# A change to a kernel

A Trainium2 kernel in Tile. Each change is traced through the code before it is run; then its result is given, and at the end why.

## The inputs

The reference program's inputs, by name, type and shape:

~~~text
L0_attn_x: float32 [8, 1024, 256]
L0_attn_w_qkv: float32 [768, 256]
L0_attn_w_proj: float32 [256, 256]
L0_attn_b_proj: float32 [256]
L0_ffn_gate_w: float32 [16, 256]
L0_ffn_gate_b: float32 [16]
L0_ffn_We1: float32 [16, 256, 128]
L0_ffn_be1: float32 [16, 128]
L0_ffn_We2: float32 [16, 128, 256]
L0_ffn_be2: float32 [16, 256]
L0_ffn_We3: float32 [16, 256, 128]
L0_ffn_be3: float32 [16, 128]
L0_ffn_ws1: float32 [256, 256]
L0_ffn_bs1: float32 [256]
L0_ffn_ws2: float32 [256, 256]
L0_ffn_bs2: float32 [256]
L0_ffn_ws3: float32 [256, 256]
L0_ffn_bs3: float32 [256]
~~~

## The kernel

This version passes the check below. Parts that the changes do not touch are left out, as marked.

~~~python
from contextlib import ExitStack
import concourse.bass as bass
import concourse.tile as tile
from concourse import mybir
from concourse.ap import dram_disjoint_views
from concourse.masks import make_identity
from concourse._compat import with_exitstack
F32 = mybir.dt.float32
I32 = mybir.dt.int32
BF16 = mybir.dt.bfloat16
U32 = mybir.dt.uint32
AF = mybir.ActivationFunctionType
ALU = mybir.AluOpType
AX = mybir.AxisListType
PSUM = bass.MemoryType.PSUM
P = 128
BIG = 3.0e38
LN_EPS = 1e-5
ATTN_EPS = 1.1920928955078125e-07
@with_exitstack
def macaron_kernel(
    ctx: ExitStack,
    tc: tile.TileContext,
    x: bass.AP,
    w_qkT: bass.AP,
    w_v: bass.AP,
    w_projT: bass.AP,
    b_proj: bass.AP,
    gate_wT: bass.AP,
    gate_b: bass.AP,
    wexp: bass.AP,
    be2: bass.AP,
    ws1: bass.AP,
    ws2: bass.AP,
    ws3: bass.AP,
    bs2: bass.AP,
    bcol: bass.AP,
    out: bass.AP,
):
    nc = tc.nc
    B, N, D = x.shape
    E = wexp.shape[1]
    WROW = wexp.shape[2]
    HD = 16
    H = D // HD
    NT = N // P
    NC = D // P
    NS = ws1.shape[1] // P
    TB = 512
    TPB = TB // P
    NB = N // TB
    NG = 4
    EPG = E // NG
    T = B * N
    K = 2
    RB = 256
# ... lines 57 to 68 stand in the diff
    ps_h = ctx.enter_context(tc.tile_pool(name="ps_h", bufs=2, space=PSUM))
    ps_y = ctx.enter_context(tc.tile_pool(name="ps_y", bufs=2, space=PSUM))
# ... lines 71 to 81 stand in the diff
        for i in range(pieces):
            nc.sync.dma_start(
                out=xt[:, i * n : (i + 1) * n, :], in_=src[:, i * n : (i + 1) * n, :]
            )
        return xt
    xs = {0: load_x(0, x_v[0], 4)}
    gwT = wp.tile([P, NC, E], F32, name="gwT")
# ... lines 89 to 94 stand in the diff
    ws3_sb = wp.tile([P, NC, NS * P], F32, name="ws3_sb")
    ws2_sb = wp.tile([P, NS, D], F32, name="ws2_sb")
    nc.scalar.dma_start(out=ws1_sb[:], in_=ws1.rearrange("(c p) i -> p c i", p=P))
    nc.scalar.dma_start(out=ws3_sb[:], in_=ws3.rearrange("(c p) i -> p c i", p=P))
    nc.scalar.dma_start(out=ws2_sb[:], in_=ws2.rearrange("(s p) d -> p s d", p=P))
    hb2 = const.tile([P, D], F32, name="hb2")
    nc.sync.dma_start(out=hb2[:], in_=bs2.partition_broadcast(P))
# ... lines 102 to 110 stand in the diff
    def load_late_weights():
# ... lines 112 to 118 stand in the diff
    ident = const.tile([P, P], F32, name="ident")
# ... lines 120 to 130 stand in the diff
        out=headmask[:], in_=headmask[:], pattern=[[-HD, P // HD], [0, HD]],
        compare_op=ALU.is_ge, fill=0.0, base=0, channel_multiplier=1,
    )
    nc.gpsimd.affine_select(
        out=headmask[:], in_=headmask[:], pattern=[[HD, P // HD], [0, HD]],
        compare_op=ALU.is_ge, fill=0.0, base=HD - 1, channel_multiplier=-1,
    )
    mask2d = headmask.rearrange("p h d -> p (h d)")
    ones = const.tile([P, P], F32, name="ones")
    nc.gpsimd.memset(ones[:], 1.0)
    nlow = const.tile([P, P], F32, name="nlow")
    nc.gpsimd.memset(nlow[:], -1.0)
    nc.gpsimd.affine_select(
        out=nlow[:], in_=nlow[:], pattern=[[-1, P]], compare_op=ALU.is_ge, fill=0.0,
        base=0, channel_multiplier=1,
    )
# ... lines 147 to 195 stand in the diff
        )
        nc.vector.tensor_tensor(
            oh, oh, rev[:, E - n : E].unsqueeze(1).to_broadcast([P, NT, n]), ALU.mult
        )
        nc.vector.tensor_reduce(mx[:], oh, axis=AX.X, op=ALU.max)
# ... lines 201 to 230 stand in the diff
        nc.vector.tensor_tensor(
            pr[:], pg[:], sm[:].unsqueeze(2).to_broadcast([P, NT, E]), ALU.subtract
        )
        nc.scalar.activation(pr[:], pr[:], AF.Exp)
        nc.vector.tensor_reduce(sm[:], pr[:], axis=AX.X, op=ALU.add)
        nc.vector.reciprocal(sm[:], sm[:])
# ... lines 237 to 242 stand in the diff
        )
        pairs = sc.rearrange("p j (q two) -> p (j q) two", two=2)
        npair = NT * E // 2
        hi = rp.tile([P, npair], F32, tag="hi", name=f"hi_{name}")
# ... lines 247 to 251 left out
        gs = rp.tile([P, NT, NG], F32, tag="gs", name=f"gs_{name}")
        g2 = rp.tile([P, NT * NG], F32, tag="g2", name=f"g2_{name}")
        l2 = rp.tile([P, NT * NG], F32, tag="l2", name=f"l2_{name}")
        gsv = gs.rearrange("p j g -> p (j g)")
        nc.vector.tensor_tensor(l2[:], lv[:, :, 0], lv[:, :, 1], ALU.max)
        nc.vector.tensor_tensor(g2[:], hv[:, :, 0], hv[:, :, 1], ALU.min)
# ... lines 258 to 277 stand in the diff
            sel.rearrange("p e j -> p j e"), oh[:, :, 0, :], oh[:, :, 1, :], ALU.add
        )
        nc.vector.tensor_tensor_scan(
            cum.rearrange("p e j -> p (e j)"), scanm.rearrange("p e j -> p (e j)"),
            sel.rearrange("p e j -> p (e j)"), 0.0, ALU.mult, ALU.add,
        )
        pr_ = ps_m.tile([P, E * NT + E], F32, tag="m", name=f"prk_{name}")
        nc.tensor.matmul(
            pr_[:, 0 : E * NT], nlow[:], sel.rearrange("p e j -> p (e j)"),
            start=True, stop=False,
        )
        nc.tensor.matmul(
            pr_[:, 0 : E * NT], ones[:], cum.rearrange("p e j -> p (e j)"),
            start=False, stop=True,
        )
# ... lines 293 to 338 stand in the diff
                min_val=0, max_val=E * CAP - RB,
                skip_runtime_bounds_check_because="counts of rows are at most all tokens",
            )
            for e in range(e0, e0 + VL):
# ... lines 343 to 425 stand in the diff
            pt = ps_m.tile([P, NC, RB], F32, tag="m", name=f"pxg_{which}_{i}")
            for s in range(NR):
                for c in range(NC):
                    nc.tensor.transpose(
                        pt[:, c, s * P : (s + 1) * P], xg[:, s, c * P : (c + 1) * P], ident[:]
                    )
            xgT = mid.tile([P, NC, RB], F32, tag="u2", name=f"xgT_{which}_{i}", bufs=3)
            nc.scalar.copy(xgT[:], pt[:])
            p1 = ps_h.tile([P, RB], F32, tag="p1", name=f"q1_{which}_{i}")
            p3 = ps_h.tile([P, RB], F32, tag="p3", name=f"q3_{which}_{i}")
            for pt_, o in ((p1, 0), (p3, NC * P)):
                for c in range(NC):
                    nc.tensor.matmul(
                        pt_[:], wc[:, o + c * P : o + (c + 1) * P], xgT[:, c, :],
                        start=(c == 0), stop=(c == NC - 1),
                    )
            h = mid.tile([P, RB], F32, tag="hb", name=f"hb_{which}_{i}", bufs=2)
            o = 2 * NC * P + D
            nc.scalar.activation(h[:], p1[:], AF.Silu, bias=wc[:, o : o + 1])
# ... lines 445 to 479 stand in the diff
                p3 = ps_h.tile([P, TB], F32, tag="p3", name=f"p3_{name}_{nb}_{s}")
# ... lines 481 to 487 stand in the diff
                nc.scalar.activation(h[:], p1[:], AF.Silu, bias=bc[:, s : s + 1])
                nc.vector.scalar_tensor_tensor(
                    h[:], p3[:], bc[:, NS + s : NS + s + 1], h[:], ALU.add, ALU.mult
                )
                hs.append(h)
                yield
            for t0 in range(0, TPB, 2):
                py = ps_y.tile([P, 2, D], F32, tag="y", name=f"py_{name}_{nb}_{t0}")
                for t in (t0, t0 + 1):
                    for s in range(NS):
                        nc.tensor.matmul(
                            py[:, t - t0, :], hs[s][:, t * P : (t + 1) * P], ws2_sb[:, s, :],
                            start=(s == 0), stop=(s == NS - 1),
                        )
                j = nb * TPB + t0
                nc.vector.scalar_tensor_tensor(
# ... lines 504 to 577 stand in the diff
            for c in range(NC):
                nc.tensor.matmul(
                    pcx[:], wv_sb[:, c, c2 * P : (c2 + 1) * P],
                    gs[:, c, c2 * P : (c2 + 1) * P], start=(c == 0), stop=(c == NC - 1),
                )
            nc.vector.tensor_tensor(cm[:, c2, :], pcx[:], mask2d, ALU.mult)
        mm = big.tile([P, NC, D], F32, tag="wc", name=f"mm_{b}", bufs=2)
        for c2 in range(NC):
            pm = ps_y.tile([P, D], F32, tag="y", name=f"pm_{b}_{c2}")
# ... lines 587 to 670 stand in the diff
    import concourse.bacc as _bacc
    from concourse.bass_utils import run_bass_kernel_spmd as _run
    a = {k: _np.asarray(v) for k, v in inputs.items()}
    f = lambda n: a["L0_ffn_" + n]
    E, NS = f("be1").shape[0], f("bs1").shape[0] // P
    D = f("We1").shape[1]
    by_chunk = lambda w: w.reshape(E, D // P, P, P).transpose(2, 0, 1, 3).reshape(P, E, -1)
    wexp = _np.concatenate(
        [
            by_chunk(f("We1")), by_chunk(f("We3")), f("We2").transpose(1, 0, 2),
            f("be1").T[:, :, None], f("be3").T[:, :, None],
        ],
        axis=2,
    )
    bcol = _np.concatenate([f("bs1").reshape(NS, P).T, f("bs3").reshape(NS, P).T], axis=1)
    w_qkv = a["L0_attn_w_qkv"]
    given = {
        "x": a["L0_attn_x"],
        "w_qkT": w_qkv[: 2 * D].T,
        "w_v": w_qkv[2 * D :].T,
        "w_projT": a["L0_attn_w_proj"].T,
        "b_proj": a["L0_attn_b_proj"],
        "gate_wT": f("gate_w").T,
        "gate_b": f("gate_b"),
        "wexp": wexp,
        "be2": f("be2"),
# ... lines 697 to 704 left out
    for name, v in given.items():
        v = _np.ascontiguousarray(v)
        arrays[f"in_{name}_dram"] = v
        args.append(
            nc.dram_tensor(
                f"in_{name}_dram", v.shape, mybir.dt.from_np(v.dtype), kind="ExternalInput"
            ).ap()
        )
    args.append(nc.dram_tensor("out_0_dram", _SHAPE, F32, kind="ExternalOutput").ap())
# ... lines 714 to 717 left out
~~~

## The check

Each version is built for the chip and then run in the instruction-level simulator with its race detector on. The run must end, and the outputs must be finite and agree with the reference within bounds. A version can fail by a data race, a semaphore race, a deadlock, NaN or inf, wrong values, a read of memory that it has not written, or a refusal by the build. The simulator fills memory that was never written with NaN and refuses most reads of bytes that still belong to an earlier tile. Tile gives a tile its slot at its first write; tiles of one tag take their slots in the order in which the code first writes them, while other ready work may be reordered; a deadlock over slots is found when the kernel is built.

## Change 1, to the kernel above

~~~diff
--- before.py
+++ after.py
@@ -57,12 +57,15 @@
     NR = RB // P
     NBLK = (K * T) // RB + E - 1
     CAP = T + RB
+    DR = D + 8
+    SKIP = 1 << 24
+    HT = TPB
     VL = 8
     NBP = -(-NBLK // VL) * VL
     MB = T // RB
     const = ctx.enter_context(tc.tile_pool(name="const", bufs=1))
     wp = ctx.enter_context(tc.tile_pool(name="weights", bufs=1))
-    xpool = ctx.enter_context(tc.tile_pool(name="xres", bufs=3))
+    xpool = ctx.enter_context(tc.tile_pool(name="xres", bufs=4))
     big = ctx.enter_context(tc.tile_pool(name="big", bufs=3))
     mid = ctx.enter_context(tc.tile_pool(name="mid", bufs=3))
     rp = ctx.enter_context(tc.tile_pool(name="route", bufs=1))
@@ -71,11 +74,13 @@
     ps_m = ctx.enter_context(tc.tile_pool(name="ps_m", bufs=2, space=PSUM))
     x_v = x.rearrange("b (p j) d -> b p j d", p=P)
     out_v = out.rearrange("b (p j) d -> b p j d", p=P)
-    xs_d = tc.dram_tile([E * CAP, D], F32, name="xs_d")
-    ys_d = tc.dram_tile([NBLK * RB, D], F32, name="ys_d")
+    xs_d = tc.dram_tile([E * CAP + RB, DR], F32, name="xs_d")
+    xs_views = dram_disjoint_views(xs_d, B * NT * K + E + 1)
+    ys_d = tc.dram_tile([K * T, D], F32, name="ys_d")
+    ys_views = dram_disjoint_views(ys_d, NBLK * NR)
+    ys_v = ys_d.rearrange("(k b p j) d -> k b p j d", k=K, b=B, p=P)
     xk_d = [tc.dram_tile([P, NT, D], F32, name=f"xk_{b}") for b in range(B)]
-    xt_d = [tc.dram_tile([P, NC, N], F32, name=f"xt_{b}") for b in range(B)]
-    xs_views = dram_disjoint_views(xs_d, B * NT * K + E)
+    xt_d = [tc.dram_tile([NB, P, NC, TB], F32, name=f"xt_{b}") for b in range(B)]
     def load_x(b, src, pieces=1):
         xt = xpool.tile([P, NT, D], F32, tag="x", name=f"x_{b}")
         n = NT // pieces
@@ -89,6 +94,7 @@
     nc.sync.dma_start(out=gwT[:], in_=gate_wT.rearrange("(c p) e -> p c e", p=P))
     gb = const.tile([P, E], F32, name="gb")
     nc.sync.dma_start(out=gb[:], in_=gate_b.partition_broadcast(P))
+    xs[1] = load_x(1, x_v[1], 2)
     bc = const.tile([P, 2 * NS], F32, name="bc")
     nc.sync.dma_start(out=bc[:], in_=bcol)
     ws1_sb = wp.tile([P, NC, NS * P], F32, name="ws1_sb")
@@ -102,9 +108,7 @@
     nc.vector.tensor_scalar(hb2[:], hb2[:], 0.5, None, ALU.mult)
     bpj = const.tile([P, D], F32, name="bpj")
     nc.sync.dma_start(out=bpj[:], in_=b_proj.partition_broadcast(P))
-    xs[1] = load_x(1, x_v[1])
     wall = wp.tile([P, E, WROW], F32, name="wall")
-    b2all = wp.tile([P, E, D], F32, name="b2all")
     wqk_sb = wp.tile([P, NC, 2 * D], F32, name="wqk_sb")
     wv_sb = wp.tile([P, NC, D], F32, name="wv_sb")
     wproj_sb = wp.tile([P, NC, D], F32, name="wproj_sb")
@@ -112,7 +116,6 @@
         for g in range(4):
             es = slice(g * E // 4, (g + 1) * E // 4)
             nc.sync.dma_start(out=wall[:, es, :], in_=wexp[:, es, :])
-            nc.sync.dma_start(out=b2all[:, es, :], in_=be2[es].partition_broadcast(P))
         nc.sync.dma_start(out=wqk_sb[:], in_=w_qkT.rearrange("(c p) f -> p c f", p=P))
         nc.sync.dma_start(out=wv_sb[:], in_=w_v.rearrange("(c p) f -> p c f", p=P))
         nc.sync.dma_start(out=wproj_sb[:], in_=w_projT.rearrange("(c p) f -> p c f", p=P))
@@ -120,11 +123,24 @@
     make_identity(nc, ident[:])
     eps_ln = const.tile([P, 1], F32, name="eps_ln")
     nc.gpsimd.memset(eps_ln[:], LN_EPS)
-    rev = const.tile([P, E], F32, name="rev")
-    eoff = const.tile([P, E], F32, name="eoff")
-    for e in range(E):
-        nc.gpsimd.memset(rev[:, e : e + 1], float(E - e))
-        nc.gpsimd.memset(eoff[:, e : e + 1], float(e * CAP))
+    def ramp(n, first, step, name):
+        t = const.tile([P, n], F32, name=name)
+        nc.gpsimd.iota(
+            t[:], pattern=[[step, n]], base=first, channel_multiplier=0,
+            allow_small_or_imprecise_dtypes=True,
+        )
+        return t
+    rev = ramp(E, E, -1, "rev")
+    eoff = ramp(E, 0, CAP, "eoff")
+    iblk = ramp(NBP, 0, 1, "iblk")
+    imb = ramp(MB, 0, RB, "imb")
+    gm1 = ramp(NG, -1, 1, "gm1")
+    before = const.tile([P, NG, NG], F32, name="before")
+    nc.gpsimd.memset(before[:], 1.0)
+    nc.gpsimd.affine_select(
+        out=before[:], in_=before[:], pattern=[[-1, NG], [1, NG]],
+        compare_op=ALU.is_gt, fill=0.0, base=0, channel_multiplier=0,
+    )
     headmask = const.tile([P, P // HD, HD], F32, name="headmask")
     nc.gpsimd.memset(headmask[:], 1.0)
     nc.gpsimd.affine_select(
@@ -147,49 +163,48 @@
     scanm = const.tile([P, E, NT], F32, name="scanm")
     nc.gpsimd.memset(scanm[:], 1.0)
     nc.gpsimd.memset(scanm[:, :, 0:1], 0.0)
-    iblk = const.tile([P, NBP], F32, name="iblk")
-    nc.gpsimd.iota(
-        iblk[:], pattern=[[1, NBP]], base=0, channel_multiplier=0,
-        allow_small_or_imprecise_dtypes=True,
-    )
-    imb = const.tile([P, MB], F32, name="imb")
-    nc.gpsimd.iota(
-        imb[:], pattern=[[RB, MB]], base=0, channel_multiplier=0,
-        allow_small_or_imprecise_dtypes=True,
-    )
-    def layernorm(xt, name):
+    def half(tag, shape, name, dtype=F32):
+        bufs = {"xn": 8, "xnT": 6, "k": 2}[tag]
+        return big.tile(shape, dtype, tag=tag, name=name, bufs=bufs)
+    def layernorm(xt, name, res, width):
         mv = rp.tile([P, NT, 2], F32, tag="mv", name=f"mv_{name}", bufs=2)
         for j in range(NT):
             st = rp.tile([P, 6], F32, tag="st", name=f"st_{name}_{j}", bufs=4)
             nc.vector.bn_stats(out=st[:], in_=xt[:, j, :])
             nc.vector.bn_aggr(out=mv[:, j, :], in_=st[:])
+            if j % 2:
+                yield
         rstd = rp.tile([P, NT], F32, tag="rstd", name=f"rstd_{name}", bufs=2)
         nc.scalar.activation(rstd[:], mv[:, :, 1], AF.Sqrt, bias=eps_ln[:])
         nc.vector.reciprocal(rstd[:], rstd[:])
         nmr = rp.tile([P, NT], F32, tag="nmr", name=f"nmr_{name}", bufs=2)
         nc.vector.scalar_tensor_tensor(nmr[:], mv[:, :, 0], -1.0, rstd[:], ALU.mult, ALU.mult)
-        xn = big.tile([P, NT, D], F32, tag="xn", name=f"xn_{name}", bufs=2)
-        for j in range(NT):
-            nc.scalar.activation(
-                xn[:, j, :], xt[:, j, :], AF.Identity, bias=nmr[:, j : j + 1],
-                scale=rstd[:, j : j + 1],
-            )
-        return xn
-    def transposed(xn, name):
-        xnT = big.tile([P, NC, N], F32, tag="xnT", name=f"xnT_{name}", bufs=3)
         for nb in range(NB):
+            xn = half("xn", [P, HT, width], f"xn_{name}_{nb}")
+            for t in range(HT):
+                j = nb * HT + t
+                nc.scalar.activation(
+                    xn[:, t, 0:D], xt[:, j, :], AF.Identity, bias=nmr[:, j : j + 1],
+                    scale=rstd[:, j : j + 1],
+                )
+            res.append(xn)
+            yield
+    def transposed(xns, name, res):
+        for nb, xn in enumerate(xns):
+            xnT = half("xnT", [P, NC, TB], f"xnT_{name}_{nb}")
             for c in range(NC):
                 pt = ps_m.tile([P, TPB, P], F32, tag="m", name=f"pt_{name}_{nb}_{c}")
                 for t in range(TPB):
                     nc.tensor.transpose(
-                        pt[:, t, :], xn[:, nb * TPB + t, c * P : (c + 1) * P], ident[:]
+                        pt[:, t, :], xn[:, t, c * P : (c + 1) * P], ident[:]
                     )
-                nc.scalar.copy(
-                    xnT[:, c, nb * TB : (nb + 1) * TB], pt.rearrange("p t n -> p (t n)")
-                )
-        return xnT
+                nc.scalar.copy(xnT[:, c, :], pt.rearrange("p t n -> p (t n)"))
+            res.append(xnT)
+            yield
+    def tile_of(halves, c, j):
+        return halves[j // HT][:, c, (j % HT) * P : (j % HT + 1) * P]
     def pick_first_max(vals, n, name, oh):
-        mx = rp.tile([P, NT], F32, tag=f"mx{n}", name=f"mx_{name}")
+        mx = rp.tile([P, NT], F32, tag="mx", name=f"mx_{name}")
         nc.vector.tensor_reduce(mx[:], vals, axis=AX.X, op=ALU.max)
         nc.vector.tensor_tensor(
             oh, vals, mx[:].unsqueeze(2).to_broadcast([P, NT, n]), ALU.is_equal
@@ -201,30 +216,20 @@
         nc.vector.tensor_tensor(
             oh, oh, mx[:].unsqueeze(2).to_broadcast([P, NT, n]), ALU.is_equal
         )
-    def pick_top2(vals, n, name, oh1, oh2):
-        pick_first_max(vals, n, f"{name}a", oh1)
-        rest = rp.tile([P, NT, n], F32, tag=f"rest{n}", name=f"rest_{name}")
-        nc.vector.scalar_tensor_tensor(rest[:], oh1, -BIG, vals, ALU.mult, ALU.add)
-        pick_first_max(rest[:], n, f"{name}b", oh2)
-    class Route:
-        pass
-    def new_route(which):
-        r = Route()
-        r.oh = rp.tile([P, B * NT, K, E], BF16, tag="oh", name=f"oh_{which}")
-        r.row = rp.tile([P, B * NT, K], F32, tag="row", name=f"row_{which}")
-        r.cw = rp.tile([P, B * NT, K], F32, tag="cw", name=f"cw_{which}", bufs=2)
-        r.base = rp.tile([P, E], F32, tag="base", name=f"base_{which}", bufs=2)
-        nc.gpsimd.tensor_copy(r.base[:], eoff[:])
-        return r
-    def route(r, which, b, xnT):
+    def new_base(which):
+        base = rp.tile([P, E], F32, tag="base", name=f"base_{which}", bufs=2)
+        nc.gpsimd.tensor_copy(base[:], eoff[:])
+        return base
+    def route(base, which, b, xns, xnT):
         name = f"{which}_{b}"
         pg = ps_m.tile([P, NT, E], F32, tag="m", name=f"pg_{name}")
         for j in range(NT):
             for c in range(NC):
                 nc.tensor.matmul(
-                    pg[:, j, :], xnT[:, c, j * P : (j + 1) * P], gwT[:, c, :],
+                    pg[:, j, :], tile_of(xnT, c, j), gwT[:, c, :],
                     start=(c == 0), stop=(c == NC - 1),
                 )
+        yield
         sm = rp.tile([P, NT], F32, tag="sm", name=f"sm_{name}")
         pr = rp.tile([P, NT, E], F32, tag="pr", name=f"pr_{name}")
         nc.vector.tensor_reduce(sm[:], pg[:], axis=AX.X, op=ALU.max)
@@ -237,6 +242,7 @@
         nc.vector.tensor_tensor(
             pr[:], pr[:], sm[:].unsqueeze(2).to_broadcast([P, NT, E]), ALU.mult
         )
+        yield
         sc = rp.tile([P, NT, E], F32, tag="sc", name=f"sc_{name}")
         nc.vector.tensor_tensor(
             sc[:], pr[:], gb[:].unsqueeze(1).to_broadcast([P, NT, E]), ALU.add
@@ -258,20 +264,36 @@
         nc.vector.tensor_tensor(g2[:], g2[:], l2[:], ALU.max)
         nc.vector.tensor_tensor(gsv, hv[:, :, 0], hv[:, :, 1], ALU.max)
         nc.vector.tensor_tensor(gsv, gsv, g2[:], ALU.add)
-        ka = rp.tile([P, NT, NG], F32, tag="ka", name=f"ka_{name}")
-        kb = rp.tile([P, NT, NG], F32, tag="kb", name=f"kb_{name}")
-        pick_top2(gs[:], NG, f"g_{name}", ka[:], kb[:])
-        nc.vector.tensor_tensor(ka[:], ka[:], kb[:], ALU.add)
-        nc.vector.tensor_scalar(ka[:], ka[:], BIG, -BIG, ALU.mult, ALU.add)
+        yield
+        cg = rp.tile([P, NT, NG, NG], F32, tag="cg", name=f"cg_{name}")
+        nc.vector.tensor_tensor(
+            cg[:], gs[:].unsqueeze(3).to_broadcast([P, NT, NG, NG]),
+            gs[:].unsqueeze(2).to_broadcast([P, NT, NG, NG]), ALU.is_ge,
+        )
+        nc.vector.tensor_tensor(
+            cg[:], cg[:], before[:].unsqueeze(1).to_broadcast([P, NT, NG, NG]), ALU.mult
+        )
+        won = rp.tile([P, NT, NG], F32, tag="won", name=f"won_{name}")
+        lost = rp.tile([P, NT, NG], F32, tag="lost", name=f"lost_{name}")
+        nc.vector.tensor_reduce(lost[:], cg.rearrange("p j a g -> p j g a"), axis=AX.X, op=ALU.add)
+        nc.vector.tensor_reduce(won[:], cg[:], axis=AX.X, op=ALU.add)
+        nc.vector.tensor_tensor(lost[:], lost[:], won[:], ALU.subtract)
+        nc.vector.tensor_tensor(
+            lost[:], lost[:], gm1[:].unsqueeze(1).to_broadcast([P, NT, NG]), ALU.is_ge
+        )
         scv = sc.rearrange("p j (g e) -> p (j g) e", e=EPG)
-        nc.vector.tensor_tensor(
-            scv, scv,
-            ka.rearrange("p j g -> p (j g)").unsqueeze(2).to_broadcast([P, NT * NG, EPG]),
-            ALU.add,
-        )
-        js = slice(b * NT, (b + 1) * NT)
-        oh = r.oh[:, js]
-        pick_top2(sc[:], E, f"e_{name}", oh[:, :, 0, :], oh[:, :, 1, :])
+        nc.vector.scalar_tensor_tensor(
+            scv,
+            lost.rearrange("p j g -> p (j g)").unsqueeze(2).to_broadcast([P, NT * NG, EPG]),
+            -BIG, scv, ALU.mult, ALU.add,
+        )
+        yield
+        oh = rp.tile([P, NT, K, E], F32, tag="oh", name=f"oh_{name}")
+        rest = rp.tile([P, NT, E], F32, tag="rest", name=f"rest_{name}")
+        pick_first_max(sc[:], E, f"{name}a", oh[:, :, 0, :])
+        nc.vector.scalar_tensor_tensor(rest[:], oh[:, :, 0, :], -BIG, sc[:], ALU.mult, ALU.add)
+        yield
+        pick_first_max(rest[:], E, f"{name}b", oh[:, :, 1, :])
         sel = rp.tile([P, E, NT], F32, tag="sel", name=f"sel_{name}")
         cum = rp.tile([P, E, NT], F32, tag="cum", name=f"cum_{name}")
         nc.vector.tensor_tensor(
@@ -293,46 +315,61 @@
         nc.tensor.matmul(
             pr_[:, E * NT : E * NT + E], ones[:], cum[:, :, NT - 1], start=True, stop=True
         )
+        yield
+        tmp2 = rp.tile([P, NT, K, E], F32, tag="tmp", name=f"tmpw_{name}")
+        nc.vector.tensor_tensor(
+            tmp2[:], oh[:], pr[:].unsqueeze(2).to_broadcast([P, NT, K, E]), ALU.mult
+        )
+        cw = rp.tile([P, NT, K], F32, tag="cw", name=f"cw_{name}", bufs=2)
+        nc.vector.tensor_reduce(cw[:], tmp2[:], axis=AX.X, op=ALU.add)
         rk = rp.tile([P, E, NT], F32, tag="rk", name=f"rk_{name}")
         nc.vector.tensor_tensor(
             rk[:], pr_[:, 0 : E * NT].rearrange("p (e j) -> p e j", j=NT),
-            r.base[:].unsqueeze(2).to_broadcast([P, E, NT]), ALU.add,
-        )
-        nc.vector.tensor_tensor(
-            r.base[:], r.base[:], pr_[:, E * NT : E * NT + E], ALU.add
-        )
+            base[:].unsqueeze(2).to_broadcast([P, E, NT]), ALU.add,
+        )
+        nc.vector.tensor_tensor(base[:], base[:], pr_[:, E * NT : E * NT + E], ALU.add)
         tmp = rp.tile([P, NT, K, E], F32, tag="tmp", name=f"tmp_{name}")
         nc.vector.tensor_tensor(
-            tmp[:], oh,
+            tmp[:], oh[:],
             rk.rearrange("p e j -> p j e").unsqueeze(2).to_broadcast([P, NT, K, E]),
             ALU.mult,
         )
-        nc.vector.tensor_reduce(r.row[:, js, :], tmp[:], axis=AX.X, op=ALU.add)
+        row = rp.tile([P, NT, K], F32, tag="row", name=f"row_{name}")
+        nc.vector.tensor_reduce(row[:], tmp[:], axis=AX.X, op=ALU.add)
         rowi = rp.tile([P, NT, K], I32, tag="rowi", name=f"rowi_{name}", bufs=2)
-        nc.vector.tensor_copy(rowi[:], r.row[:, js, :])
-        tmp2 = rp.tile([P, NT, K, E], F32, tag="tmp", name=f"tmp2_{name}")
-        nc.vector.tensor_tensor(
-            tmp2[:], oh, pr[:].unsqueeze(2).to_broadcast([P, NT, K, E]), ALU.mult
-        )
-        nc.vector.tensor_reduce(r.cw[:, js, :], tmp2[:], axis=AX.X, op=ALU.add)
-        nc.vector.tensor_scalar(r.cw[:, js, :], r.cw[:, js, :], 0.5, None, ALU.mult)
-        return rowi
-    def dispatch(b, xn, rowi):
-        for j in range(NT):
-            for k in range(K):
-                v = xs_views[(b * NT + j) * K + k]
-                nc.gpsimd.indirect_dma_start(
-                    out=v[:, :],
-                    out_offset=bass.IndirectOffsetOnAxis(ap=rowi[:, j, k : k + 1], axis=0),
-                    in_=xn[:, j, :], in_offset=None,
-                )
-    def block_map(r, which):
-        cnt = rp.tile([P, E], F32, tag="cnt", name=f"cnt_{which}")
-        nc.vector.tensor_tensor(cnt[:], r.base[:], eoff[:], ALU.subtract)
+        nc.vector.tensor_copy(rowi[:], row[:])
+        yield
+        for k in range(K):
+            for nb in range(NB):
+                xn = xns[nb]
+                js = slice(nb * HT, (nb + 1) * HT)
+                nc.gpsimd.iota(
+                    xn[:, :, D:DR].bitcast(I32), pattern=[[1, HT], [0, DR - D]],
+                    base=k * T + b * N + nb * HT, channel_multiplier=NT,
+                )
+                nc.gpsimd.tensor_scalar(
+                    xn[:, :, D + 1 : D + 2], cw[:, js, k : k + 1], 0.5, None, ALU.mult
+                )
+                for t in range(HT):
+                    j = nb * HT + t
+                    v = xs_views[(b * NT + j) * K + k]
+                    nc.gpsimd.indirect_dma_start(
+                        out=v[:, :],
+                        out_offset=bass.IndirectOffsetOnAxis(
+                            ap=rowi[:, j, k : k + 1], axis=0
+                        ),
+                        in_=xn[:, t, :], in_offset=None,
+                    )
+                yield
+    def block_map(base, which):
         last = rp.tile([1, E], I32, tag="last", name=f"last_{which}")
-        nc.vector.tensor_copy(last[:], r.base[0:1, :])
-        zeros = big.tile([P, NR, D], F32, tag="wc", name=f"zeros_{which}", bufs=2)
-        nc.gpsimd.memset(zeros[:], 0.0)
+        nc.vector.tensor_copy(last[:], base[0:1, :])
+        fill = big.tile([P, NR, DR], F32, tag="wc", name=f"fill_{which}", bufs=2)
+        nc.gpsimd.memset(fill[:], 0.0)
+        nc.gpsimd.iota(
+            fill[:, :, D : D + 1].bitcast(I32), pattern=[[0, NR], [0, 1]], base=SKIP,
+            channel_multiplier=0,
+        )
         for e0 in range(0, E, VL):
             _, lv = nc.values_load_multi_w_load_instructions(
                 last[0:1, e0 : e0 + VL], engines=[mybir.EngineType.SP],
@@ -343,83 +380,74 @@
                 v = xs_views[B * NT * K + e]
                 nc.sync.dma_start(
                     out=v[bass.ds(lv[e - e0], RB), :].rearrange("(p s) d -> p s d", s=NR),
-                    in_=zeros[:],
-                )
-        big_ = mid.tile([P, E, MB], F32, tag="u1", bufs=4, name=f"nbt_{which}")
-        nc.vector.tensor_tensor(
-            big_[:], cnt[:].unsqueeze(2).to_broadcast([P, E, MB]),
-            imb[:].unsqueeze(1).to_broadcast([P, E, MB]), ALU.is_gt,
-        )
-        nb_ = rp.tile([P, E], F32, tag="nb", name=f"nb_{which}")
+                    in_=fill[:],
+                )
+        v = xs_views[B * NT * K + E]
+        nc.sync.dma_start(
+            out=v[E * CAP : E * CAP + RB, :].rearrange("(p s) d -> p s d", s=NR), in_=fill[:]
+        )
+        cnt = rp.tile([1, E], F32, tag="cnt", name=f"cnt_{which}")
+        nc.vector.tensor_tensor(cnt[:], base[0:1, :], eoff[0:1, :], ALU.subtract)
+        big_ = half("xn", [1, E, MB], f"more_{which}")
+        nc.vector.tensor_tensor(
+            big_[:], cnt[:].unsqueeze(2).to_broadcast([1, E, MB]),
+            imb[0:1, :].unsqueeze(1).to_broadcast([1, E, MB]), ALU.is_gt,
+        )
+        nb_ = rp.tile([1, E], F32, tag="nb", name=f"nb_{which}")
         nc.vector.tensor_reduce(nb_[:], big_[:], axis=AX.X, op=ALU.add)
-        end = rp.tile([P, E], F32, tag="end", name=f"end_{which}")
-        nc.vector.tensor_tensor_scan(end[:], ones[:, 0:E], nb_[:], 0.0, ALU.mult, ALU.add)
-        cmp_ = big.tile([1, NBP, E], F32, tag="kq", bufs=1, name=f"cmp_{which}")
+        end = rp.tile([1, E], F32, tag="end", name=f"end_{which}")
+        nc.vector.tensor_tensor_scan(end[:], ones[0:1, 0:E], nb_[:], 0.0, ALU.mult, ALU.add)
+        cmp_ = half("xn", [1, NBP, E], f"after_{which}", BF16)
         nc.vector.tensor_tensor(
             cmp_[:], iblk[0:1, :].unsqueeze(2).to_broadcast([1, NBP, E]),
-            end[0:1, :].unsqueeze(1).to_broadcast([1, NBP, E]), ALU.is_ge,
+            end[:].unsqueeze(1).to_broadcast([1, NBP, E]), ALU.is_ge,
         )
         ev = rp.tile([1, NBP], F32, tag="ev", name=f"ev_{which}")
         rv = rp.tile([1, NBP], F32, tag="rv", name=f"rv_{which}")
         ok = rp.tile([1, NBP], F32, tag="ok", name=f"ok_{which}")
         nc.vector.tensor_reduce(ev[:], cmp_[:], axis=AX.X, op=ALU.add)
         nc.vector.tensor_tensor(
-            cmp_[:], cmp_[:], nb_[0:1, :].unsqueeze(1).to_broadcast([1, NBP, E]), ALU.mult
+            cmp_[:], cmp_[:], nb_[:].unsqueeze(1).to_broadcast([1, NBP, E]), ALU.mult
         )
         nc.vector.tensor_reduce(rv[:], cmp_[:], axis=AX.X, op=ALU.add)
         nc.vector.tensor_scalar(ok[:], ev[:], float(E), float(RB), ALU.is_lt, ALU.mult)
-        nc.vector.tensor_scalar(ev[:], ev[:], float(E - 1), None, ALU.min)
         nc.vector.tensor_tensor(rv[:], iblk[0:1, :], rv[:], ALU.subtract)
         nc.vector.tensor_tensor(rv[:], rv[:], ok[:], ALU.mult)
-        r.emap = rp.tile([1, NBP], I32, tag="emap", name=f"emap_{which}", bufs=2)
-        nc.vector.tensor_copy(r.emap[:], ev[:])
         nc.vector.scalar_tensor_tensor(rv[:], ev[:], float(CAP), rv[:], ALU.mult, ALU.add)
-        r.rmap = rp.tile([1, NBP], I32, tag="rmap", name=f"rmap_{which}", bufs=2)
-        nc.vector.tensor_copy(r.rmap[:], rv[:])
-        shift = rp.tile([P, E], F32, tag="shift", name=f"shift_{which}", bufs=2)
-        nc.vector.tensor_tensor(shift[:], end[:], nb_[:], ALU.subtract)
-        nc.vector.scalar_tensor_tensor(
-            shift[:], shift[:], float(RB), eoff[:], ALU.mult, ALU.subtract
-        )
-        r.shift = shift
-        r.ypos = rp.tile([P, B * NT, K], I32, tag="ypos", name=f"ypos_{which}", bufs=2)
-    def out_rows(r, which, b):
-        js = slice(b * NT, (b + 1) * NT)
-        tmp = rp.tile([P, NT * K, E], F32, tag="tmp", name=f"tmpy_{which}_{b}")
-        nc.vector.tensor_tensor(
-            tmp[:], r.oh[:, js].rearrange("p j k e -> p (j k) e"),
-            r.shift[:].unsqueeze(1).to_broadcast([P, NT * K, E]), ALU.mult,
-        )
-        yp = rp.tile([P, NT * K], F32, tag="yp", name=f"yp_{which}_{b}")
-        nc.vector.tensor_reduce(yp[:], tmp[:], axis=AX.X, op=ALU.add)
-        nc.vector.tensor_tensor(
-            r.ypos[:, js, :].rearrange("p j k -> p (j k)"), yp[:],
-            r.row[:, js, :].rearrange("p j k -> p (j k)"), ALU.add,
-        )
-    def blocks(r, which):
+        rmap = rp.tile([1, NBP], I32, tag="rmap", name=f"rmap_{which}", bufs=2)
+        nc.vector.tensor_copy(rmap[:], rv[:])
+        nc.vector.tensor_scalar(ev[:], ev[:], float(E - 1), None, ALU.min)
+        emap = rp.tile([1, NBP], I32, tag="emap", name=f"emap_{which}", bufs=2)
+        nc.vector.tensor_copy(emap[:], ev[:])
+        return emap, rmap
+    def blocks(maps, which):
+        emap, rmap = maps
         evals, rvals = {}, {}
         st = {}
+        ENG = mybir.EngineType
         def load(i):
             if i % VL == 0:
                 _, evals[i // VL] = nc.values_load_multi_w_load_instructions(
-                    r.emap[0:1, i : i + VL], engines=[mybir.EngineType.Pool],
+                    emap[0:1, i : i + VL], engines=[ENG.SP, ENG.DVE],
                     min_val=0, max_val=E - 1,
                     skip_runtime_bounds_check_because="block_map clamps it",
                 )
                 _, rvals[i // VL] = nc.values_load_multi_w_load_instructions(
-                    r.rmap[0:1, i : i + VL], engines=[mybir.EngineType.SP],
-                    min_val=0, max_val=E * CAP - RB,
+                    rmap[0:1, i : i + VL], engines=[ENG.SP],
+                    min_val=0, max_val=E * CAP,
                     skip_runtime_bounds_check_because="block_map clamps it",
                 )
             ev, rv = evals[i // VL][i % VL], rvals[i // VL][i % VL]
-            xg = mid.tile([P, NR, D], F32, tag="u1", name=f"xg_{which}_{i}", bufs=4)
+            xg = mid.tile([P, NR, DR], F32, tag="u1", name=f"xg_{which}_{i}", bufs=5)
             nc.sync.dma_start(
                 out=xg[:], in_=xs_d[bass.ds(rv, RB), :].rearrange("(p s) d -> p s d", s=NR)
             )
+            b2c = mid.tile([P, D], F32, tag="b2c", name=f"b2c_{which}_{i}", bufs=2)
+            nc.sync.dma_start(
+                out=b2c[:], in_=be2[bass.ds(ev, 1), :].to_broadcast([P, D])
+            )
             wc = big.tile([P, WROW], F32, tag="wc", name=f"wc_{which}_{i}", bufs=2)
-            nc.gpsimd.tensor_copy(wc[:].unsqueeze(1), wall[:, bass.ds(ev, 1), :])
-            b2c = mid.tile([P, D], F32, tag="b2c", name=f"b2c_{which}_{i}", bufs=2)
-            nc.gpsimd.tensor_copy(b2c[:].unsqueeze(1), b2all[:, bass.ds(ev, 1), :])
+            nc.vector.tensor_copy(wc[:].unsqueeze(1), wall[:, bass.ds(ev, 1), :])
             st[i] = (xg, wc, b2c)
         def first(i):
             xg, wc, b2c = st[i]
@@ -445,35 +473,45 @@
             nc.vector.scalar_tensor_tensor(
                 h[:], p3[:], wc[:, o + 1 : o + 2], h[:], ALU.add, ALU.mult
             )
-            st[i] = (h, wc, b2c)
+            st[i] = (xg, h, wc, b2c)
         def second(i):
-            h, wc, b2c = st.pop(i)
+            xg, h, wc, b2c = st.pop(i)
             py = ps_y.tile([P, NR, D], F32, tag="y", name=f"qy_{which}_{i}")
+            yo = mid.tile([P, NR, D], F32, tag="u3", name=f"yo_{which}_{i}", bufs=3)
             for s in range(NR):
                 nc.tensor.matmul(
                     py[:, s, :], h[:, s * P : (s + 1) * P],
                     wc[:, 2 * NC * P : 2 * NC * P + D], start=True, stop=True,
                 )
-            yo = mid.tile([P, NR, D], F32, tag="u3", name=f"yo_{which}_{i}", bufs=2)
-            nc.vector.tensor_tensor(
-                yo[:], py[:], b2c[:].unsqueeze(1).to_broadcast([P, NR, D]), ALU.add
-            )
-            nc.sync.dma_start(
-                out=ys_d[i * RB : (i + 1) * RB, :].rearrange("(p s) d -> p s d", s=NR),
-                in_=yo[:],
-            )
+            for s in range(NR):
+                nc.scalar.activation(
+                    yo[:, s, :], py[:, s, :], AF.Copy, scale=xg[:, s, D + 1 : D + 2]
+                )
+                nc.vector.scalar_tensor_tensor(
+                    yo[:, s, :], b2c[:], xg[:, s, D + 1 : D + 2], yo[:, s, :],
+                    ALU.mult, ALU.add,
+                )
+                nc.gpsimd.indirect_dma_start(
+                    out=ys_views[i * NR + s][:, :],
+                    out_offset=bass.IndirectOffsetOnAxis(
+                        ap=xg[:, s, D : D + 1].bitcast(I32), axis=0
+                    ),
+                    in_=yo[:, s, :], in_offset=None,
+                    bounds_check=K * T - 1, oob_is_err=False,
+                )
         for i in range(NBLK):
             load(i)
             first(i)
             if i >= 1:
                 second(i - 1)
-            if i < B:
-                out_rows(r, which, i)
             yield
         second(NBLK - 1)
     def shared_units(xt, xnT, name):
         for nb in range(NB):
-            cols = slice(nb * TB, (nb + 1) * TB)
+            nc.vector.tensor_tensor(
+                xt[:, nb * HT : (nb + 1) * HT, :], xt[:, nb * HT : (nb + 1) * HT, :],
+                hb2[:].unsqueeze(1).to_broadcast([P, HT, D]), ALU.add,
+            )
             hs = []
             for s in range(NS):
                 p1 = ps_h.tile([P, TB], F32, tag="p1", name=f"p1_{name}_{nb}_{s}")
@@ -481,7 +519,7 @@
                 for pt, w in ((p1, ws1_sb), (p3, ws3_sb)):
                     for c in range(NC):
                         nc.tensor.matmul(
-                            pt[:], w[:, c, s * P : (s + 1) * P], xnT[:, c, cols],
+                            pt[:], w[:, c, s * P : (s + 1) * P], xnT[nb][:, c, :],
                             start=(c == 0), stop=(c == NC - 1),
                         )
                 h = mid.tile([P, TB], F32, tag="u2", name=f"hs_{name}_{nb}_{s}", bufs=3)
@@ -504,74 +542,75 @@
                     xt[:, j : j + 2, :], py[:], 0.5, xt[:, j : j + 2, :], ALU.mult, ALU.add
                 )
                 yield
-    def combine(r, which, b, xt):
+    def combine(which, b, xt):
+        for j in range(0, NT, 2):
+            for k in range(K):
+                y = mid.tile([P, 2, D], F32, tag="u1", name=f"y_{which}_{b}_{j}_{k}", bufs=5)
+                nc.sync.dma_start(out=y[:], in_=ys_v[k, b, :, j : j + 2, :])
+                nc.vector.tensor_tensor(
+                    xt[:, j : j + 2, :], xt[:, j : j + 2, :], y[:], ALU.add
+                )
+            yield
+    def attention(b, xt, axn, axnT):
+        kh, qh = [], []
+        ks = mid.tile([P, NB, D], F32, tag="u3", name=f"ks_{b}", bufs=3)
+        pgs = [
+            ps_h.tile([P, D], F32, tag="p3", name=f"pgs_{b}_{c}") for c in range(NC)
+        ]
+        nc.vector.tensor_tensor(
+            xt[:], xt[:], bpj[:].unsqueeze(1).to_broadcast([P, NT, D]), ALU.add
+        )
         for j in range(NT):
-            g = mid.tile([P, K, D], F32, tag="u1", name=f"g_{which}_{b}_{j}", bufs=4)
-            for k in range(K):
-                nc.gpsimd.indirect_dma_start(
-                    out=g[:, k, :], out_offset=None, in_=ys_d[:, :],
-                    in_offset=bass.IndirectOffsetOnAxis(
-                        ap=r.ypos[:, b * NT + j, k : k + 1], axis=0
-                    ),
-                )
-            for k in range(K):
-                nc.vector.scalar_tensor_tensor(
-                    xt[:, j, :], g[:, k, :], r.cw[:, b * NT + j, k : k + 1], xt[:, j, :],
-                    ALU.mult, ALU.add,
-                )
-            yield
-    def add_bias(xt, bias):
-        nc.gpsimd.tensor_tensor(
-            xt[:], xt[:], bias[:].unsqueeze(1).to_broadcast([P, NT, D]), ALU.add
-        )
-    def attention(b, xt):
-        axn = layernorm(xt, f"a{b}")
-        add_bias(xt, bpj)
-        axnT = transposed(axn, f"a{b}")
-        yield
-        kq = big.tile([P, NT, 2 * D], F32, tag="kq", name=f"kq_{b}", bufs=1)
-        for j in range(NT):
-            pk = ps_h.tile([P, 2 * D], F32, tag="p1", name=f"pk_{b}_{j}")
+            nb, t = divmod(j, HT)
+            if t == 0:
+                kh.append(half("k", [P, HT, D], f"k_{b}_{nb}"))
+                qh.append(half("xn", [P, HT, D], f"q_{b}_{nb}"))
+            pk = ps_h.tile([P, 2, D], F32, tag="p1", name=f"pk_{b}_{j}")
             for c in range(NC):
                 nc.tensor.matmul(
-                    pk[:], axnT[:, c, j * P : (j + 1) * P], wqk_sb[:, c, :],
+                    pk.rearrange("p k d -> p (k d)"), tile_of(axnT, c, j), wqk_sb[:, c, :],
                     start=(c == 0), stop=(c == NC - 1),
                 )
-            nc.scalar.activation(kq[:, j, :], pk[:], AF.Relu)
+            nc.scalar.activation(kh[nb][:, t, :], pk[:, 1, :], AF.Relu)
+            nc.scalar.activation(qh[nb][:, t, :], pk[:, 0, :], AF.Relu)
+            for c in range(NC):
+                nc.tensor.matmul(
+                    pgs[c][:], axn[nb][:, t, c * P : (c + 1) * P], kh[nb][:, t, :],
+                    start=(j == 0), stop=(j == NT - 1),
+                )
+            if t == HT - 1:
+                nc.vector.tensor_reduce(
+                    ks[:, nb, :], kh[nb].rearrange("p j d -> p d j"), axis=AX.X, op=ALU.add
+                )
             yield
-        ks = mid.tile([P, D], F32, tag="b2c", name=f"ks_{b}", bufs=2)
-        nc.vector.tensor_reduce(
-            ks[:], kq[:, :, D : 2 * D].rearrange("p j d -> p d j"), axis=AX.X, op=ALU.add
-        )
         pks = ps_y.tile([P, D], F32, tag="y", name=f"pks_{b}")
-        nc.tensor.matmul(pks[:], ones[:], ks[:], start=True, stop=True)
+        for nb in range(NB):
+            nc.tensor.matmul(
+                pks[:], ones[:], ks[:, nb, :], start=(nb == 0), stop=(nb == NB - 1)
+            )
         ksb = mid.tile([P, D], F32, tag="b2c", name=f"ksb_{b}", bufs=2)
         nc.scalar.copy(ksb[:], pks[:])
         gs = big.tile([P, NC, D], F32, tag="wc", name=f"gsum_{b}", bufs=2)
         for c in range(NC):
-            pgs = ps_h.tile([P, D], F32, tag="p3", name=f"pgs_{b}_{c}")
-            for j in range(NT):
-                nc.tensor.matmul(
-                    pgs[:], axn[:, j, c * P : (c + 1) * P], kq[:, j, D : 2 * D],
-                    start=(j == 0), stop=(j == NT - 1),
-                )
-            nc.scalar.copy(gs[:, c, :], pgs[:])
+            nc.scalar.copy(gs[:, c, :], pgs[c][:])
+        yield
+        qT = []
+        for nb in range(NB):
+            den = rp.tile([P, HT, H], F32, tag="den", name=f"den_{b}_{nb}", bufs=2)
+            qk = half("k", [P, HT, D], f"qk_{b}_{nb}")
+            nc.vector.tensor_tensor(
+                qk[:], qh[nb][:], ksb[:].unsqueeze(1).to_broadcast([P, HT, D]), ALU.mult
+            )
+            nc.vector.tensor_reduce(
+                den[:], qk.rearrange("p j (h d) -> p j h d", d=HD), axis=AX.X, op=ALU.add
+            )
+            nc.vector.tensor_scalar(den[:], den[:], ATTN_EPS, None, ALU.add)
+            nc.vector.reciprocal(den[:], den[:])
+            qv = qh[nb].rearrange("p j (h d) -> p j h d", d=HD)
+            nc.vector.tensor_tensor(
+                qv, qv, den[:].unsqueeze(3).to_broadcast([P, HT, H, HD]), ALU.mult
+            )
             yield
-        den = rp.tile([P, NT, H], F32, tag="den", name=f"den_{b}")
-        qs = big.tile([P, NT, D], F32, tag="xn", name=f"qs_{b}", bufs=2)
-        nc.vector.tensor_tensor(
-            qs[:], kq[:, :, 0:D], ksb[:].unsqueeze(1).to_broadcast([P, NT, D]), ALU.mult
-        )
-        nc.vector.tensor_reduce(
-            den[:], qs.rearrange("p j (h d) -> p j h d", d=HD), axis=AX.X, op=ALU.add
-        )
-        nc.vector.tensor_scalar(den[:], den[:], ATTN_EPS, None, ALU.add)
-        nc.vector.reciprocal(den[:], den[:])
-        nc.vector.tensor_tensor(
-            qs.rearrange("p j (h d) -> p (j h) d", d=HD),
-            kq[:, :, 0:D].rearrange("p j (h d) -> p j h d", d=HD),
-            den[:].unsqueeze(3).to_broadcast([P, NT, H, HD]), ALU.mult,
-        )
         cm = mid.tile([P, NC, P], F32, tag="hb", name=f"cm_{b}", bufs=2)
         for c2 in range(NC):
             pcx = ps_h.tile([P, P], F32, tag="p3", name=f"pcx_{b}_{c2}")
@@ -587,84 +626,104 @@
             nc.tensor.matmul(pm[:], cm[:, c2, :], wproj_sb[:, c2, :], start=True, stop=True)
             nc.scalar.copy(mm[:, c2, :], pm[:])
         yield
-        qT = transposed(qs, f"q{b}")
-        yield
+        yield from transposed(qh, f"q{b}", qT)
         for j in range(0, NT, 2):
             pp = ps_y.tile([P, 2, D], F32, tag="y", name=f"pp_{b}_{j}")
             for t in range(2):
                 for c in range(NC):
                     nc.tensor.matmul(
-                        pp[:, t, :], qT[:, c, (j + t) * P : (j + t + 1) * P], mm[:, c, :],
+                        pp[:, t, :], tile_of(qT, c, j + t), mm[:, c, :],
                         start=(c == 0), stop=(c == NC - 1),
                     )
             nc.vector.tensor_tensor(xt[:, j : j + 2, :], pp[:], xt[:, j : j + 2, :], ALU.add)
             yield
-    def prepare(r, which, b, res):
-        xt = xs[b]
-        xn = layernorm(xt, f"f{which}_{b}")
-        add_bias(xt, hb2)
-        yield
-        xnT = transposed(xn, f"f{which}_{b}")
-        res[b] = xnT
-        yield
-        rowi = route(r, which, b, xnT)
-        yield
-        dispatch(b, xn, rowi)
-        yield
     def run(*gens):
-        live = list(gens)
+        live = [g for g in gens if g is not None]
         while live:
             for g in list(live):
                 if next(g, StopIteration) is StopIteration:
                     live.remove(g)
-    LATE = 2
-    xnTs = {}
-    r0 = new_route(0)
-    run(prepare(r0, 0, 0, xnTs))
-    load_late_weights()
-    for b in range(B):
-        gens = []
-        if b + 2 < B:
-            xs[b + 2] = load_x(b + 2, x_v[b + 2])
-        if b + 1 < B:
-            gens.append(prepare(r0, 0, b + 1, xnTs))
-        if b < B - LATE:
-            gens.append(shared_units(xs[b], xnTs.pop(b), f"s0_{b}"))
-        run(*gens)
+    xns, xnTs = {}, {}
+    def normed(which, b):
+        xns[b], xnTs[b] = [], []
+        yield from layernorm(xs[b], f"f{which}_{b}", xns[b], DR)
+        yield from transposed(xns[b], f"f{which}_{b}", xnTs[b])
+    LATE = 3
+    base = new_base(0)
+    for r in range(B + 1):
+        if r == 1:
+            load_late_weights()
+        if 2 <= r + 1 < B:
+            xs[r + 1] = load_x(r + 1, x_v[r + 1])
+        s = r - 2
+        run(
+            normed(0, r) if r < B else None,
+            route(base, 0, r - 1, xns.pop(r - 1), xnTs[r - 1]) if r >= 1 else None,
+            shared_units(xs[s], xnTs.pop(s), f"s0_{s}") if 0 <= s < B - LATE else None,
+        )
+        if 0 <= s < B - LATE:
+            nc.sync.dma_start(out=xk_d[s][:], in_=xs.pop(s)[:])
+    maps = block_map(base, 0)
+    for s in range(B - LATE, B - 1):
+        run(shared_units(xs[s], xnTs.pop(s), f"s0_{s}"))
+        nc.sync.dma_start(out=xk_d[s][:], in_=xs.pop(s)[:])
+    run(blocks(maps, 0))
+    s = B - 1
+    late = shared_units(xs[s], xnTs.pop(s), f"s0_{s}")
+    base = new_base(1)
+    axns = {}
+    def begin(b):
+        yield from combine(0, b, xs[b])
+        axns[b] = ([], [])
+        yield from layernorm(xs[b], f"a{b}", axns[b][0], D)
+        yield from transposed(axns[b][0], f"a{b}", axns[b][1])
+    def finish(b):
+        yield from normed(1, b)
         if b < B - LATE:
             nc.sync.dma_start(out=xk_d[b][:], in_=xs.pop(b)[:])
-    block_map(r0, 0)
-    run(shared_units(xs[B - 2], xnTs.pop(B - 2), f"s0_{B - 2}"))
-    nc.sync.dma_start(out=xk_d[B - 2][:], in_=xs.pop(B - 2)[:])
-    run(blocks(r0, 0))
-    late = shared_units(xs[B - 1], xnTs.pop(B - 1), f"s0_{B - 1}")
-    r1 = new_route(1)
-    def middle(b):
-        yield from combine(r0, 0, b, xs[b])
-        yield from attention(b, xs[b])
-        yield from prepare(r1, 1, b, xnTs)
-        if b < B - 1:
-            nc.sync.dma_start(out=xk_d[b][:], in_=xs.pop(b)[:])
-            nc.sync.dma_start(out=xt_d[b][:], in_=xnTs.pop(b)[:])
+            for nb in range(NB):
+                nc.sync.dma_start(out=xt_d[b][nb], in_=xnTs[b][nb][:])
+        yield from route(base, 1, b, xns.pop(b), xnTs[b])
     xs[0] = load_x(0, xk_d[0])
-    for b in range(B):
-        if b + 1 < B - 1:
-            xs[b + 1] = load_x(b + 1, xk_d[b + 1])
-        run(middle(b), *([late] if b == 0 else []))
-    block_map(r1, 1)
-    run(shared_units(xs[B - 1], xnTs.pop(B - 1), f"s1_{B - 1}"))
-    run(blocks(r1, 1))
-    order = [B - 1, *range(B - 1)]
-    for n, b in enumerate(order):
-        gens = []
-        if b < B - 1:
-            xs[b] = load_x(b, xk_d[b])
-            xnT = big.tile([P, NC, N], F32, tag="xnT", name=f"xnTr_{b}", bufs=3)
-            nc.sync.dma_start(out=xnT[:], in_=xt_d[b][:])
-            gens.append(shared_units(xs[b], xnT, f"s1_{b}"))
-        gens.append(combine(r1, 1, b, xs[b]))
-        run(*gens)
-        nc.sync.dma_start(out=out_v[b], in_=xs.pop(b)[:])
+    xs[1] = load_x(1, xk_d[1])
+    for r in range(B + 2):
+        if 2 <= r + 1 < B - 1:
+            xs[r + 1] = load_x(r + 1, xk_d[r + 1])
+        s = r - 3
+        run(
+            finish(r - 2) if r >= 2 else None,
+            attention(r - 1, xs[r - 1], *axns.pop(r - 1)) if 1 <= r <= B else None,
+            begin(r) if r < B else None,
+            late if r == 0 else None,
+            shared_units(xs[s], xnTs.pop(s), f"s1_{s}") if s >= B - LATE else None,
+        )
+        if r == 0:
+            nc.sync.dma_start(out=xk_d[B - 1][:], in_=xs.pop(B - 1)[:])
+        if r == B - 2:
+            xs[B - 1] = load_x(B - 1, xk_d[B - 1])
+    maps = block_map(base, 1)
+    s = B - 1
+    run(shared_units(xs[s], xnTs.pop(s), f"s1_{s}"))
+    def reload(b):
+        xs[b] = load_x(b, xk_d[b])
+        xnTs[b] = []
+        for nb in range(NB):
+            xnT = half("xnT", [P, NC, TB], f"xnTr_{b}_{nb}")
+            nc.sync.dma_start(out=xnT[:], in_=xt_d[b][nb])
+            xnTs[b].append(xnT)
+    reload(0)
+    run(blocks(maps, 1))
+    late = list(range(B - LATE, B))
+    for b in range(B - LATE):
+        if b + 1 < B - LATE:
+            reload(b + 1)
+        run(
+            shared_units(xs[b], xnTs.pop(b), f"s1_{b}"),
+            combine(1, late[0], xs[late[0]]) if late else None,
+            combine(1, b, xs[b]),
+        )
+        for o in (late.pop(0), b) if late else (b,):
+            nc.sync.dma_start(out=out_v[o], in_=xs.pop(o)[:])
 _SHAPE = (8, 1024, 256)
 def kernel(**inputs):
     import numpy as _np
~~~

### Trace

1. Hunks in order.
 - Sizes: `DR = D + 8`, `SKIP`, `HT`; `xres` gets 4 slots.
 - DRAM: `xs_d` has rows of `DR` and `RB` extra rows, `ys_d` is by token, `xt_d` is by halves; the view counts change.
 - Loads: `xs[1]` earlier; `b2all` gone.
 - Constants: iota ramps, `before`.
 - `layernorm`, `transposed`: half tiles, tags `xn` (8), `xnT` (6), `k` (2).
 - `route`: new group choice, float `oh`, scatter inside.
 - `block_map`: skip rows, one-partition maps.
 - `blocks`: DVE weight copy, DMA of `be2`, scaled scatter to `ys_d`.
 - `shared_units` adds `hb2`; `combine` reads by plain DMA; `attention` holds `pgs` over the loop.
 - Driver: pipelined rounds, `LATE = 3`.

2. Sizes. B=8, N=1024, D=256, so NT=8, NC=2, NB=2, HT=4, T=8192, MB=32. `hv[:, :, 0]` and `hv[:, :, 1]` give two pairs per group, so EPG=4 and E=16. NBLK=64+15=79, NBP=80, CAP=8448. Largest `xn` tile: 4·264·4=4224 B; `more` is 16·32·4=2048 B and `after` is 80·16·2=2560 B. `b2all` (16 KiB) and `kq` (16 KiB) go; `xn` gains about 17 KiB, `xres` and `k` 8 KiB each. Growth is small.

3. Do the ramps hold the old values? `rev` is 16−e, `eoff` is 8448e, `imb` is 256m: yes. `before[a,g]` keeps 1 where −a+g>0. `cg[a,g]` is then "earlier a is at least g". `lost` counts earlier groups that beat g, `won` the later ones g beats or ties. The rank is lost+(3−g−won); rank ≥2 means lost−won ≥ g−1, which is `gm1`. Masked groups get −BIG, finite. Ties go to the lower index, as the first-max choice did.

4. Row layout. Token number is b·1024+8p+j; the iota gives `k*T + b*N + nb*HT` + t + 8p with j=4nb+t. `ys_v` is "(k b p j) d", which agrees. Column D+1 then gets 0.5·cw, after the iota on the same tile; Tile orders the overlap, and orders k=1's rewrite after k=0's scatters. All 264 columns are written before `in_=xn[:, t, :]` is read: the activation fills 0:D and the iota the rest.

5. Can a block read unwritten rows? A block of expert e covers tokens and at most 255 tail rows; the fill writes 256 rows from `last`. A spare block has ev=16 before the clamp, ok=0, so rv=16·8448=135168, where the extra fill stands, within `E*CAP + RB`. `max_val=E * CAP` allows it. The clamp to 15 now comes after rv, so `emap` is legal. `cmp_` in BF16 holds counts up to 32, exact.

6. Scatter to `ys_d`: every (k, token) pair occupies one row of one block, so the writes are disjoint and all 16384 rows are written. Fill rows carry 2^24, above `bounds_check=K * T - 1`, and are dropped with `oob_is_err=False`. `combine` reads through `ys_d`, not through a view, in the form in which blocks read `xs_d`. Value: scale·py+scale·b2c, the old weighted sum.

7. Operands in `second`: ScalarE reads PSUM `py` and an SBUF [P,1] scale; the Trainium skill's ScalarE page allows a per-partition scale operand. `AF.Copy` with it is not ruled out there. The DVE operation has SBUF inputs all from partition 0. The gpsimd operations touch no PSUM. ev is loaded for SP and DVE, exactly the engines that use it.

8. First phase slots. Round r: x live r+1, r, r−1, r−2; the load of r+1 takes the slot of r−3, whose store was emitted at the end of round r−1. `xnT` of r takes the halves of r−3, consumed by `shared_units` in round r−1. At r=7 batch 4 was consumed at r=6; 5, 6, 7 then fill all six slots, and are popped later. `xn` needs 4 of 8.

9. Second phase. x: at r=2 live 0..3; `finish(0)` stores 0 before r=3 loads 4. At r=5 live 3..6; at the end of r=6 live 5, 6 and the new 7. `xn` per round: two old `axn`, two f, two q, two new `axn`, eight in all. `xnT` order: f at steps 7 and 8, a at 11 and 12, q at 13 and 14. With old `axnT` that is six before q; q takes the `axnT` slots, free after `pk_7`. f batches 5 and 6 live one more round, and round 8 has no `begin`.

10. Does `pgs` block `p3`? Attention holds both slots through j=7. `late` runs at r=0, before any attention. At r=8 `shared_units` of batch 5 meets `attention(7)`. Its p3_00 waits. Silu on p1_00, p1_01 and p1_10 drains into three `u2` slots; p1_11 holds one `p1` slot since the fourth `u2` tile waits. pk_6 and pk_7 cycle through the other. `pgs` then completes.

11. Does `pks` close a cycle there? In code order the four `py` tiles precede `pks` in tag `y`, and they need p3. But `nc.scalar.copy(gs[:, c, :], pgs[c][:])` reads only `pgs`, and `gs` takes a `wc` slot that earlier work freed. The copies free `p3`, shared work proceeds, then `pks`. No cycle.

12. Accumulation: each `pgs` has its own bank, so starts of other groups do not clear its bits; the Trainium skill's PSUM page limits a first matmul's clearing to its bank and quadrants.

13. Last phase. Before the loop x holds 5, 6, 7, 0: four slots. At b=0 `reload(1)` asks for a fifth. It waits for 5 or 0; 5 needs `combine(1, 5)` and the store to `out_v[5]`, neither needing x_1. Both come later in code on the sync queue, but other ready work may be reordered ahead, so the slot frees. At b=1 live are 6, 7, 1 and 2, which fits.

14. Values of the residual. `hb2` is added once per layer per batch, in `shared_units`, after that layer's layernorm: rounds r and r+2 in phase one, later rounds for 5, 6, 7, and after reload for 0..4. `bpj` is added in `attention` after `begin` normalised. x_7 is complete when stored after r=0. `pk[:, 1, :]` is k, as `D : 2 * D` was.

15. Attention tiles. `kh` fills both `k` slots; `qk` 0 reuses the first after its `pgs` matmuls and `ks` reduction. `qh` is divided in place after `qk` reads it. `ks` is summed over both halves by two accumulating matmuls. `mv`, `rstd` and `nmr` have two slots for two concurrent layernorms, neither waiting on a later one.

16. Weighing. No certain fault was found. The riskiest accesses are the scatter to `ys_views` by index from `xg`, closed by the iota and the fill with `SKIP`, and the fifth x tile at `reload(1)`, closed by the independence of x_5's store. Remaining doubt is a builder rule on the dropped rows or the `Copy` scale. The forecast is a pass.

Verdict before the run: it passes the check (chance of passing: 77 in 100).

### Result

The version passed the check. It also gave the right result on a Trainium2 chip.

## Why change 1 passed

A near version read memory that it had not written, or went out of bounds:

~~~text
RuntimeError: Attempt to read data for sbuf tensor xn_f0_0_0_195 (id: 44) accessed memory that's partially uninitialized
~~~

From that version to this one:

~~~diff
--- before.py
+++ after.py
@@ -345,5 +345,5 @@
                 js = slice(nb * HT, (nb + 1) * HT)
                 nc.gpsimd.iota(
-                    xn[:, :, D : D + 1].bitcast(I32), pattern=[[1, HT], [0, 1]],
+                    xn[:, :, D:DR].bitcast(I32), pattern=[[1, HT], [0, DR - D]],
                     base=k * T + b * N + nb * HT, channel_multiplier=NT,
                 )
~~~

The easiest place to break is the widened row. `DR = D + 8` gives each token row 264 columns, and `in_=xn[:, t, :]` scatters all of them, though only three parts mean anything: the normalised values in 0:D, the token number in column D and half the gate weight in column D + 1. Every other column still needs a writer, because the check refuses a read of memory that was never written. That rule is the check's, and the message shows it applied.

In `layernorm` the activation fills `xn[:, t, 0:D]`. The iota over `xn[:, :, D:DR]`, pattern `[[1, HT], [0, DR - D]]`, fills the other eight, and the `tensor_scalar` then overwrites column D + 1.

The near version's iota wrote only `D : D + 1`. With the weight in D + 1, columns D + 2 to D + 7 had no writer: six floats, 24 of a row's 1056 bytes. The message names `xn_f0_0_0`, the first half of batch 0, as partially uninitialized. The reader is likely the first indirect scatter, as the message gives no instruction.

No printed arithmetic uses those six columns: blocks take 0:D, D and D + 1. So by the code their contents would not alter the output; no chip run of the near version is shown. Fill rows are safe because `nc.gpsimd.memset(fill[:], 0.0)` covers the whole tile.

The trace in hindsight. Step 4 decided it: "All 264 columns are written before" the scatter, with the activation and the iota named as writers. Step 16 ranked the row indices and the fifth x tile higher, although the near failure lay in the padding.

Step 14 is false in "x_7 is complete when stored after r=0": only the shared part is in; `combine(0, b, xs[b])` adds the routed part in `begin(7)`, at r=7. Its "later rounds for 5, 6, 7" is also false for 7, whose second shared pass runs after that loop.

Steps 10 and 11 took NS = 2 without deriving it from the printed `f("bs1").shape[0] // P`. E = 16 in step 2 leaned on `hv`, defined in left-out lines. The result settles the doubts over dropped rows, the `Copy` scale, the `pgs` slots and `reload(1)`.

To carry over. When a row is widened and then moved whole by a DMA, count the columns that each writer covers, padding included, before the first read; the check refuses unwritten padding even if no later arithmetic uses it.
